# A change to a kernel

A Trainium2 kernel in raw Bass. Each change is traced through the code before it is run; then its result is given, and at the end why.

## The inputs

From the reference program:

~~~python
kernel_name = 'mk_early_fusion_d1_tok_img768_r4_1ec06c'
~~~

The reference program's inputs, by name, type and shape:

~~~text
x: float32 [32, 3, 224, 224]
txt: float32 [32, 77, 192]
L0_tok_W: float32 [192, 768]
L0_tok_b: float32 [192]
L0_attn_qkv_w: float32 [576, 192]
L0_attn_proj_w: float32 [192, 192]
L0_attn_proj_b: float32 [192]
L0_attn_rpe_w: float32 [16, 8]
L0_ffn_w1: float32 [512, 192, 16]
L0_ffn_w2: float32 [192, 512, 16]
~~~

## The kernel

This version passes the check below. Parts that the changes do not touch are left out, as marked.

~~~python
from contextlib import ExitStack
import numpy as np
import concourse.bass as bass
from concourse import mybir
F32 = mybir.dt.float32
F16 = mybir.dt.float16
I32 = mybir.dt.int32
ALU = mybir.AluOpType
ACT = mybir.ActivationFunctionType
AX_X = mybir.AxisListType.X
P = 128
B = 32
N_IMG = 196
N_TXT = 77
N = N_IMG + N_TXT
C = 192
H = 12
D = C // H
HC = C // 2
KP = 6
GRID = int(N ** 0.5)
NG = GRID * GRID
SKIP = N - NG
TT = 91
NT = N // TT
HID = 512
HB = HID // P
NCP = 16
# ... lines 29 to 31 left out
NX = N + 4
GW = 2 * N
ATT_TILES = 27
S_BUF = 3
E_BUF = 4
SLOTS = (12, 16, 16)
NSLOT = sum(SLOTS)
N_CONST = 16 * 10
SLOT0 = (0, 12, 28)
MAGIC = 1.5 * 2.0 ** 23
H_KNOT = 8.0 / 13.0
XSCALE = 1.0 / (4.0 * H_KNOT)
XBIAS = (4.0 / H_KNOT + 3.0) / 4.0 - 0.5
XLO, XHI = -0.5, 19.0 / 4.0 - 0.5
EPS = 1e-5
VS = 8192.0
EXP_BITS = 0x7F800000
QSCALE = D ** -0.5
N_CD, N_CA = 21, 9
W1_PIECE, W2_PIECE = 4, 8
N_PIECE = 24 // W1_PIECE + NCP * HB // W2_PIECE
N_WEXP = 6
N_LN = 9
N_FIX = 3 * 24 + 3
def att_tile(u):
    g, r = divmod(u, 9)
    return (4 * g + r // 2, r % 2) if r < 8 else (g, None)
def fixes_before(u):
    g, r = divmod(u, 9)
    return g * 25 + 3 * r
JOBS = ([("tok", t) for t in range(NT)] + [("yT", t) for t in range(NT)] + [("qk", j) for j in range(4)]
        + [("v", t) for t in range(NT)] + [("oT", t) for t in range(3)] + [("proj", t) for t in range(NT)]
        + [("zT", t) for t in range(NT)])
JOB = {job: j for j, job in enumerate(JOBS)}
EVAC_BY = {"tok": "dve", "yT": "act", "qk": "act", "v": "act", "oT": "act", "proj": "dve", "zT": "act"}
def evac_engine(job):
    if job[0] == "qk" and job[1] >= 2:
        return "dve"
    return EVAC_BY[job[0]]
def evac_count(j):
    e = evac_engine(JOBS[j])
    return e, sum(evac_engine(x) == e for x in JOBS[:j + 1])
N_EVAC = {e: sum(evac_engine(x) == e for x in JOBS) for e in ("act", "dve")}
def plan_front():
    s = [(("tok", t), 2.0) for t in range(NT)] + [(("ln", 0), 5.0)]
    s += [(("yT", t), 0.7) for t in range(NT)] + [(("qk", j), 1.0) for j in range(4)]
    s += [(("v", t), 0.7) for t in range(NT)]
    for u in range(ATT_TILES + 2):
        if u < ATT_TILES:
            s.append((("scores", u), 0.8))
        if 1 <= u <= ATT_TILES:
            s.append((("pT", u - 1), 0.4))
        if u >= 2:
            s.append((("pv", u - 2), 0.8))
    s.append((("norm", 0), 3.0))
    s += [(("oT", t), 0.5) for t in range(3)] + [(("proj", t), 0.7) for t in range(NT)]
    s += [(("ln", 1), 5.0)] + [(("zT", t), 0.5) for t in range(NT)]
    return s
def plan_prep(g):
    order = ["d0", "d1", "d2", "a0", "a1", "a2", "a3", "d3", "d4", "a4", "d5", "d6", "d7", "d8", "d9",
             "d10", "d11", "d12", "a5", "d13", "a6", "d14", "d15", "a7", "d16", "a8", "d17", "d18", "d19", "d20"]
    return [(("prep", g, o), 0.4) for o in order]
def plan_back():
    s = plan_prep(0)
    s += [(("slot", 0, k), 2.7) for k in range(SLOTS[0])]
    s += [(("hidden", b), 0.5) for b in range(HB)] + plan_prep(1)
    for k in range(SLOTS[1]):
        s.append((("slot", 1, k), 1.15))
        if k == 2:
            s += plan_prep(2)
    s += [(("slot", 2, k), 1.15) for k in range(SLOTS[2])]
    s += [(("ffn_out", 0), 0.5)] + [(("res", t), 0.5) for t in range(NT)]
    return s
def merge(front, back):
    tf, tb = sum(w for _, w in front), sum(w for _, w in back)
    keyed, at = [], 0.0
    for n, (s, w) in enumerate(front):
        keyed.append((at / tf, 1, n, s, "f"))
        at += w
    at = 0.0
    for n, (s, w) in enumerate(back):
        keyed.append((at / tb, 0, n, s, "b"))
        at += w
    return [(side, s) for _, _, _, s, side in sorted(keyed, key=lambda k: k[:3])]
def plan_body(has_front, has_back):
    f = plan_front() if has_front else []
    b = plan_back() if has_back else []
    m = merge(f, b)
    return m + ([("f", ("keep", 0))] if has_front else [])
def build(nc, xT, txt, tok_w, tok_b, wqkv, wproj, proj_b, rpe, w1, w2, ident_in, mask_in, small_in, sel_in, out):
    with ExitStack() as ctx:
        def sb(name, shape, dt=F32):
            return ctx.enter_context(nc.sbuf_tensor(name, shape, dt))
        def sem(name):
            return ctx.enter_context(nc.semaphore(name))
# ... lines 127 to 138 left out
        small = sb("small", [P, 8])
        x_sb = sb("x_sb", [P, KP, N_IMG])
        h_sb = sb("h_sb", [TT, NT, C])
# ... lines 142 to 146 left out
        yT = sb("yT", [HC, 2, N])
# ... lines 148 to 152 left out
        pT = sb("pT_sb", [TT, 2, 3 * P])
# ... lines 154 to 158 left out
        oT = yT
        x1 = sb("x1", [P, GW])
        x2 = sb("x2", [P, HB, N])
        vtmp = sb("vtmp", [P, 4, GW])
        val = sb("val", [P, 2, 4, 2, GW], F16)
        idx = sb("idx", [P, 2, 4, GW], F16)
# ... lines 165 to 168 left out
        g_ = sb("g_", [P, GW])
        ta = sb("ta", [P, GW])
        ty = sb("ty", [P, GW])
        mask = sb("mask", [P, 2, GW], F16)
        basis = sb("basis", [P, E_BUF, 2, GW], F16)
        yf = sb("yf", [P, 2, N])
        o_sb = sb("o_sb", [TT, NT, C])
        pf = [ctx.enter_context(nc.psum_tensor(f"pf{b}", [P, 512], F32)) for b in range(HB)]
        ps = [ctx.enter_context(nc.psum_tensor(f"ps{b}", [P, 512], F32)) for b in range(2)]
        pt = ctx.enter_context(nc.psum_tensor("pt", [P, 512], F32))
        po = ctx.enter_context(nc.psum_tensor("po", [P, 512], F32))
# ... lines 180 to 189 left out
        s_wlo = sem("s_wlo")
# ... lines 191 to 198 left out
        s_ln = sem("s_ln")
        s_var = sem("s_var")
        s_rstd = sem("s_rstd")
        s_hb = sem("s_hb")
        s_dup = sem("s_dup")
        s_keep = sem("s_keep")
# ... lines 205 to 215 left out
        s_cd = sem("s_cd")
        s_ca = sem("s_ca")
        s_basis = sem("s_basis")
# ... lines 219 to 221 left out
        s_rT = sem("s_rT")
        s_res = sem("s_res")
        def wait(eng, s, value):
            if isinstance(value, int) and value <= 0:
                return
            eng.wait_ge(s, value)
        def first(img):
            return isinstance(img, int) and img == 0
        def apart(eng):
            eng.nop(nofuse=True)
        def wait_job(eng, img, j):
            e, n = evac_count(j)
            wait(eng, s_evac[e], img * N_EVAC[e] + n)
# ... lines 235 to 243 left out
        def stage(n, src):
            flat = val[:, n % 2, :, :, :].rearrange("p a b c -> p (a b c)").bitcast(F32)
            a, b = src.shape[1:]
            return flat[:, 0:a * b].rearrange("p (a b) -> p a b", a=a)
        def cols(t):
            return slice(TT * t, TT * t + TT)
        block = ctx.enter_context(nc.Block())
        def run(eng, do_front, do_back, between=None):
            def body(i, has_front, has_back):
                for side, step in plan_body(has_front, has_back):
                    if side == "f":
                        do_front(i, step)
                    else:
                        do_back(i - 1, step)
            body(0, True, False)
            if between:
                between()
            body(1, True, True)
            with eng.Fori(2, B) as i:
                body(i, True, True)
            body(B, False, True)
        @block.sync
        def _(eng):
            for dst, src in ((tokw_sb, tok_w), (tokb_sb, tok_b), (wqkv_sb, wqkv), (wproj_sb, wproj),
                             (projb_sb, proj_b), (rpe_sb, rpe), (ident, ident_in), (masks, mask_in), (small, small_in),
                             (sel, sel_in)):
                dst_ap = dst[tuple(slice(None) for _ in dst.shape)]
                eng.dma_start(dst_ap, src).then_inc(s_const, 16)
            def load(i):
                eng.dma_start(x_sb[:, :, :], xT[i]).then_inc(s_x, 16)
            def load_txt(i):
                eng.dma_start(h_sb[TT - N_TXT:TT, 2, :], txt[i]).then_inc(s_txt, 16)
            load(0)
            load_txt(0)
            eng.dma_start(w1_32[:, :, :], w1).then_inc(s_wffn, 16)
            eng.dma_start(w2_32[:, :, :], w2).then_inc(s_wffn, 16)
            def body(i, has_next, has_back):
                if has_next:
                    eng.wait_ge(s_job, (i - 1) * len(JOBS) + NT)
                    load(i)
                    eng.wait_ge(s_keep, i)
                    load_txt(i)
                if has_back:
                    eng.wait_ge(s_res, (i - 1) * NT)
                    eng.dma_start(out[i - 2].rearrange("(t p) c -> p t c", p=TT), o_sb[:, :, :]).then_inc(s_out, 16)
            body(1, True, False)
            with eng.Fori(2, B) as i:
                body(i, True, True)
            body(B, False, True)
            body(B + 1, False, True)
            eng.wait_ge(s_out, 16 * B)
        @block.tensor
        def _(eng):
# ... lines 297 to 411 left out
            def back(i, step):
                kind = step[0]
                if kind == "slot":
                    _, g, k = step
                    n = SLOT0[g] + k
                    eng.wait_ge(s_basis, i * NSLOT + n + 1)
                    e = basis[:, n % E_BUF, :, :]
                    if g == 0 and k == 0:
                        wait(eng, s_ffn, i * 2)
                        wait(eng, s_res, i * NT)
                    if g == 1 and k == 0:
                        eng.wait_ge(s_hid, i * HB + 2)
                    for half in range(2):
                        hi, lo = (e[:, x, N * half:N * half + N] for x in range(2))
                        if g == 0:
                            c = 2 * k + half
                            for b in range(HB):
                                w_hi = w1_16[:, c, P * b:P * b + P]
                                w_lo = w1_16[:, c, HID + P * b:HID + P * b + P]
                                products = ((w_hi, hi), (w_hi, lo), (w_lo, hi))
                                for n_, (w, x) in enumerate(products):
                                    mm = nc.tensor.matmul(pf[b][:, 0:N], w, x, start=(c == 0 and n_ == 0),
                                                          stop=(c == 23 and n_ == 2))
                        else:
                            c = k * HB + 2 * (g - 1) + half
                            start, stop = g == 1 and k == 0 and half == 0, g == 2 and k == 15 and half == 1
                            w_hi, w_lo, w_both = (w2_16[:, c, P * x:P * x + P] for x in range(3))
                            products = ((0, w_hi, hi, start, False), (0, w_hi, lo, False, False),
                                        (0, w_lo, hi, False, stop), (1, w_both, hi, start, False),
                                        (1, w_both, lo, False, stop))
                            for m, w, x, first_mm, last_mm in products:
                                mm = nc.tensor.matmul(pf[m][:, 0:N], w, x, start=first_mm, stop=last_mm)
                    mm.then_inc(s_slot, 1)
                elif kind == "res":
                    t = step[1]
                    eng.wait_ge(s_ffn, i * 2 + 2)
                    eng.wait_ge(s_hid, i * HB + HB)
                    if t == 2:
                        eng.wait_ge(s_res, i * NT + 1)
                    dst = pf[2 + t % 2]
                    nc.tensor.matmul(dst[0:TT, 0:P], yf[:, 0, cols(t)], ident[:, :], start=True, stop=True)
                    mm = nc.tensor.matmul(dst[0:TT, P:C], yf[:, 1, cols(t)], sel[:, :], start=True, stop=True)
                    mm.then_inc(s_rT, 1)
            eng.wait_ge(s_const, N_CONST)
            run(eng, front, back, lambda: eng.wait_ge(s_wlo, N_PIECE))
        @block.scalar
        def _(eng):
            act = nc.scalar.activation
            def front(i, step):
# ... lines 461 to 474 left out
                elif kind == "oT":
# ... lines 476 to 478 left out
                    else:
                        act(oT[:, :, 0:SKIP], src[0:HC, 0:2 * P].rearrange("p (c n) -> p c n", c=2)[:, :, 0:SKIP],
                            ACT.Copy).then_inc(s_evac["act"], 1)
                elif kind == "zT":
                    if t == 0:
                        wait(eng, s_cd, (i - 1) * 3 * N_CD + 3)
                    act(x1[:, :].rearrange("p (c n) -> p c n", c=2)[:, :, cols(t)],
                        src[:, 0:2 * TT].rearrange("p (c n) -> p c n", c=2), ACT.Copy,
                        bias=XBIAS, scale=XSCALE).then_inc(s_evac["act"], 1)
                elif kind == "scores":
                    u = t
# ... lines 490 to 494 left out
                elif kind == "pT":
                    u = t
                    eng.wait_ge(s_ptr, i * ATT_TILES + u + 1)
                    if u >= 2:
                        eng.wait_ge(s_pv, i * ATT_TILES + u - 1)
                    act(pT[:, u % 2, :], pt[0:TT, 0:3 * P], ACT.Copy).then_inc(s_ptc, 1)
            def back(i, step):
                kind = step[0]
                if kind == "prep" and step[2][0] == "a":
                    g, o = step[1], int(step[2][1:])
                    base_d, base_a = (i * 3 + g) * N_CD, (i * 3 + g) * N_CA
                    s0, e1, e0, s1 = (vtmp[:, m, :] for m in range(4))
                    if o == 0:
                        eng.wait_ge(s_cd, base_d + 3)
                        act(ta[:, :], g_[:, :], ACT.Abs, scale=4.0).then_inc(s_ca, 1)
                    elif o == 1:
                        eng.wait_ge(s_ca, base_a + 1)
                        act(e0, ta[:, :], ACT.Copy, scale=-VS, bias=VS).then_inc(s_ca, 1)
                    elif o == 2:
                        act(s0, ta[:, :], ACT.Square, scale=-1.0, bias=1.0).then_inc(s_ca, 1)
                    elif o == 3:
                        act(ty[:, :], ta[:, :], ACT.Abs, scale=-1.0, bias=1.0).then_inc(s_ca, 1)
                    elif o == 4:
                        eng.wait_ge(s_cd, base_d + 5)
                        act(s1, e1, ACT.Square, scale=4.0).then_inc(s_ca, 1)
                    else:
                        m, d_op = ((0, 13), (2, 14), (3, 16), (1, 17))[o - 5]
                        eng.wait_ge(s_cd, base_d + d_op)
                        act(val[:, g % 2, m, 0, :], vtmp[:, m, :], ACT.Copy).then_inc(s_ca, 1)
                elif kind == "hidden":
                    b = step[1]
                    if b == 0:
                        eng.wait_ge(s_slot, i * NSLOT + SLOTS[0])
                        eng.wait_ge(s_cd, i * 3 * N_CD + 3)
                    act(x2[:, b, :], pf[b][:, 0:N], ACT.Identity, scale=wback[:, 0:1],
                        bias=small[:, 7:8]).then_inc(s_hid, 1)
                elif kind == "ffn_out":
                    eng.wait_ge(s_slot, (i + 1) * NSLOT)
                    wait(eng, s_rT, i * NT)
                    for m in range(2):
                        act(yf[:, m, :], pf[m][:, 0:N], ACT.Copy, scale=wback[:, 1:2]).then_inc(s_ffn, 1)
# ... lines 536 to 546 left out
            run(eng, front, back)
        @block.vector
        def _(eng):
            ve = nc.vector
            def front(i, step):
# ... lines 552 to 561 left out
                elif kind == "ln":
# ... lines 563 to 570 left out
                    for m in range(NT):
                        eng.wait_ge(s_ln, base + m + 1)
                        apart(eng)
                        ve.bn_aggr(mv[:, m, :], stats[:, m, :]).then_inc(s_ln, 1)
                    eng.wait_ge(s_rstd, i * 2 + t + 1)
                    if t == 1:
                        wait_job(eng, i, JOB[("yT", NT - 1)])
                    else:
                        if not first(i):
# ... lines 580 to 628 left out
                elif kind == "proj":
                    if t == 0:
                        eng.wait_ge(s_hb, i + 1)
                    ve.tensor_tensor(h_sb[:, t, :], src[0:TT, 0:C], h_sb[:, t, :], ALU.add).then_inc(s_evac["dve"], 1)
            def back(i, step):
                kind = step[0]
                if kind == "prep" and step[2][0] == "d":
# ... lines 636 to 639 left out
                    V = [vtmp[:, m, :] for m in range(4)]
                    s0, e1, e0, s1 = V
                    I = [idx[:, st, m, :] for m in range(4)]
                    ts, stt, tt = ve.tensor_scalar, ve.scalar_tensor_tensor, ve.tensor_tensor
                    if o == 0:
                        if g == 0:
                            wait_job(eng, i, JOB[("zT", NT - 1)])
                        else:
                            eng.wait_ge(s_hid, i * HB + 2 * g)
                        op = ts(x4, x4, XLO, XHI, ALU.max, ALU.min)
                    elif o == 1:
                        eng.wait_ge(s_cd, d + 1)
                        op = ts(I[0], x4, MAGIC, MAGIC, ALU.add, ALU.subtract)
                    elif o == 2:
                        eng.wait_ge(s_cd, d + 2)
                        op = tt(g_[:, :], x4, I[0], ALU.subtract)
                    elif o == 3:
                        eng.wait_ge(s_cd, d + 3)
                        op = ts(e1, g_[:, :], -0.25, 0.25, ALU.max, ALU.min)
                    elif o == 4:
                        eng.wait_ge(s_cd, d + 4)
                        op = stt(e1, e1, 2.0, g_[:, :], ALU.mult, ALU.subtract)
                    elif o in (5, 6, 7):
                        m = o - 4
                        op = stt(I[m], g_[:, :], 0.25 * m - 0.5, I[0], ALU.is_ge, ALU.add)
                    elif o == 8:
                        eng.wait_ge(s_ca, a + 4)
                        op = stt(ty[:, :], ty[:, :], -1.5, s0, ALU.add, ALU.mult)
                    elif o == 9:
                        op = stt(e0, s0, -3.0, e0, ALU.add, ALU.mult)
                    elif o == 10:
                        eng.wait_ge(s_cd, d + 9)
                        op = ts(ta[:, :], ty[:, :], -2.0 * VS, VS, ALU.mult, ALU.add)
                    elif o == 11:
                        op = ts(ty[:, :], ty[:, :], 2.0 * VS, 2.0 * VS, ALU.mult, ALU.add)
                    elif o == 12:
                        eng.wait_ge(s_cd, d + 11)
                        op = tt(V[0], ta[:, :], e0, ALU.subtract)
                    elif o == 13:
                        op = tt(V[2], ta[:, :], e0, ALU.add)
                    elif o == 14:
                        eng.wait_ge(s_ca, a + 5)
                        op = stt(e1, s1, -3.0, e1, ALU.add, ALU.mult)
                    elif o == 15:
                        eng.wait_ge(s_cd, d + 15)
                        op = stt(V[3], e1, 4.0 * VS, ty[:, :], ALU.mult, ALU.add)
                    elif o == 16:
                        op = stt(V[1], e1, -4.0 * VS, ty[:, :], ALU.mult, ALU.add)
                    else:
                        m = (0, 2, 3, 1)[o - 17]
                        eng.wait_ge(s_ca, a + 6 + o - 17)
                        op = tt(val[:, st, m, 1, :], V[m], val[:, st, m, 0, :], ALU.subtract)
                    op.then_inc(s_cd, 1)
                elif kind == "slot":
                    _, g, k = step
                    n = SLOT0[g] + k
                    st = g % 2
                    if k == 0:
                        eng.wait_ge(s_cd, (i * 3 + g + 1) * N_CD)
                    wait(eng, s_slot, i * NSLOT + n - E_BUF + 1)
                    e = basis[:, n % E_BUF, :, :]
                    mk = mask[:, n % 2, :]
                    parts = []
                    if g == 0:
                        for half in range(2):
                            c = 2 * k + half
                            if c < NCP:
                                m, scal, x0 = c % 4, float(c // 4 + (c % 4 > 0)), 0
                            else:
                                m, x0 = (c - NCP) % 4, N
                                base = 2 * ((c - NCP) // 4) + (m > 0)
                                scal = small[:, base:base + 1]
                            parts.append((slice(N * half, N * half + N), slice(x0, x0 + N), m, scal))
                    else:
                        m = k % 4
                        parts.append((slice(0, GW), slice(0, GW), m, float(k // 4 + (m > 0))))
# ... lines 716 to 762 left out
            run(eng, front, back)
        @block.gpsimd
        def _(eng):
            gp = nc.gpsimd
            def front(i, step):
                kind, t = step
                if kind == "ln":
                    base = (i * 2 + t) * N_LN
                    eng.wait_ge(s_ln, base + 6)
                    apart(eng)
                    gp.tensor_scalar(rstd[:, :], mv[:, :, 1], EPS, 1.0, ALU.add, ALU.mult).then_inc(s_var, 1)
                    eng.wait_ge(s_var, i * 2 + t + 1)
                    gp.tensor_tensor(rstd[:, :], rstd[:, :], small[0:TT, 6:7].broadcast_to([TT, NT]),
                                     ALU.pow).then_inc(s_rstd, 1)
                    if t == 0:
                        eng.wait_ge(s_ln, base + 9)
                        gp.tensor_tensor(h_sb[:, :, :], h_sb[:, :, :],
                                         projb_sb[:, :].unsqueeze(1).broadcast_to([TT, NT, C]),
                                         ALU.add).then_inc(s_hb, 1)
                    else:
                        for m in range(NT):
                            eng.wait_ge(s_ln, base + 6 + m + 1)
                            apart(eng)
                            gp.tensor_copy(z[:, m, C:256], z[:, m, P:C]).then_inc(s_dup, 1)
                elif kind == "keep":
                    wait(eng, s_res, i * NT)
                    apart(eng)
                    gp.tensor_copy(hres[:, :, :], h_sb[:, :, :]).then_inc(s_keep, 1)
            def back(i, step):
                pass
            eng.wait_ge(s_wmax, 2)
            gp.partition_all_reduce(wmax[:, 2:4], wmax[:, 0:2], P, bass.bass_isa.ReduceOp.max).then_inc(s_wall, 1)
            eng.wait_ge(s_const, N_CONST)
            run(eng, front, back)
def _bucket():
    alpha, beta, gamma = 1.9, 3.8, 15.2
    co = np.stack(np.meshgrid(np.arange(GRID), np.arange(GRID), indexing="ij"), -1).reshape(-1, 2).astype(np.float64)
    dis = np.round(np.sqrt(((co[:, None] - co[None]) ** 2).sum(-1)))
    far = np.minimum(np.round(alpha + np.log(np.maximum(dis, 1e-9) / alpha) / np.log(gamma / alpha) * (beta - alpha)),
                     beta).astype(np.int64)
    return np.where(dis <= alpha, np.round(dis).astype(np.int64), far)
def _constants():
# ... lines 805 to 808 left out
        for m, w, at in ((1, W1, 0), (2, W2, W1)):
# ... lines 810 to 812 left out
    small = np.zeros((P, 8), np.float32)
    for n in range(4):
        small[:64, n], small[64:, n] = n, n + 1
# ... lines 816 to 819 left out
    sel = np.tile(np.eye(64, dtype=np.float32), (2, 1))
    return np.eye(P, dtype=np.float32), masks, small, sel
def kernel(x, txt, L0_tok_W, L0_tok_b, L0_attn_qkv_w, L0_attn_proj_w, L0_attn_proj_b, L0_attn_rpe_w, L0_ffn_w1,
# ... lines 823 to 826 left out
    x, txt, tw, tb, qkv, pw, pb, rw, w1, w2 = (np.asarray(a) for a in (
        x, txt, L0_tok_W, L0_tok_b, L0_attn_qkv_w, L0_attn_proj_w, L0_attn_proj_b, L0_attn_rpe_w, L0_ffn_w1,
        L0_ffn_w2))
# ... lines 830 to 836 left out
    ident, masks, small, sel = _constants()
    arrays = {
# ... lines 839 to 841 left out
        "rpe": c(np.tile(rw, (HC // D, 1))), "w1": c(w1l), "w2": c(w2l), "ident_in": ident, "mask_in": masks,
# ... lines 843 to 845 left out
    args = [nc.dram_tensor(n, v.shape, mybir.dt.from_np(v.dtype), kind="ExternalInput").ap() for n, v in arrays.items()]
    out = nc.dram_tensor("out", (B, N, C), F32, kind="ExternalOutput").ap()
# ... lines 848 to 851 left out
~~~

## The check

Each version is built for the chip and then run in the instruction-level simulator with its race detector on. The run must end, and the outputs must be finite and agree with the reference within bounds. A version can fail by a data race, a semaphore race, a deadlock, NaN or inf, wrong values, a read of memory that it has not written, or a refusal by the build. The simulator fills memory that was never written with NaN and refuses most reads of bytes that still belong to an earlier tile.

## Change 1, to the kernel above

~~~diff
--- before.py
+++ after.py
@@ -32,13 +32,14 @@
 NX = N + 4
 GW = 2 * N
 ATT_TILES = 27
+HOP = 0.2
 S_BUF = 3
 E_BUF = 4
 SLOTS = (12, 16, 16)
 NSLOT = sum(SLOTS)
 N_CONST = 16 * 10
 SLOT0 = (0, 12, 28)
-MAGIC = 1.5 * 2.0 ** 23
+IDX0 = 1536.0
 H_KNOT = 8.0 / 13.0
 XSCALE = 1.0 / (4.0 * H_KNOT)
 XBIAS = (4.0 / H_KNOT + 3.0) / 4.0 - 0.5
@@ -47,7 +48,7 @@
 VS = 8192.0
 EXP_BITS = 0x7F800000
 QSCALE = D ** -0.5
-N_CD, N_CA = 21, 9
+N_CD, N_CA, N_CP = 11, 15, 4
 W1_PIECE, W2_PIECE = 4, 8
 N_PIECE = 24 // W1_PIECE + NCP * HB // W2_PIECE
 N_WEXP = 6
@@ -72,52 +73,144 @@
     e = evac_engine(JOBS[j])
     return e, sum(evac_engine(x) == e for x in JOBS[:j + 1])
 N_EVAC = {e: sum(evac_engine(x) == e for x in JOBS) for e in ("act", "dve")}
-def plan_front():
-    s = [(("tok", t), 2.0) for t in range(NT)] + [(("ln", 0), 5.0)]
-    s += [(("yT", t), 0.7) for t in range(NT)] + [(("qk", j), 1.0) for j in range(4)]
-    s += [(("v", t), 0.7) for t in range(NT)]
-    for u in range(ATT_TILES + 2):
-        if u < ATT_TILES:
-            s.append((("scores", u), 0.8))
-        if 1 <= u <= ATT_TILES:
-            s.append((("pT", u - 1), 0.4))
-        if u >= 2:
-            s.append((("pv", u - 2), 0.8))
-    s.append((("norm", 0), 3.0))
-    s += [(("oT", t), 0.5) for t in range(3)] + [(("proj", t), 0.7) for t in range(NT)]
-    s += [(("ln", 1), 5.0)] + [(("zT", t), 0.5) for t in range(NT)]
-    return s
-def plan_prep(g):
-    order = ["d0", "d1", "d2", "a0", "a1", "a2", "a3", "d3", "d4", "a4", "d5", "d6", "d7", "d8", "d9",
-             "d10", "d11", "d12", "a5", "d13", "a6", "d14", "d15", "a7", "d16", "a8", "d17", "d18", "d19", "d20"]
-    return [(("prep", g, o), 0.4) for o in order]
-def plan_back():
-    s = plan_prep(0)
-    s += [(("slot", 0, k), 2.7) for k in range(SLOTS[0])]
-    s += [(("hidden", b), 0.5) for b in range(HB)] + plan_prep(1)
-    for k in range(SLOTS[1]):
-        s.append((("slot", 1, k), 1.15))
-        if k == 2:
-            s += plan_prep(2)
-    s += [(("slot", 2, k), 1.15) for k in range(SLOTS[2])]
-    s += [(("ffn_out", 0), 0.5)] + [(("res", t), 0.5) for t in range(NT)]
-    return s
-def merge(front, back):
-    tf, tb = sum(w for _, w in front), sum(w for _, w in back)
-    keyed, at = [], 0.0
-    for n, (s, w) in enumerate(front):
-        keyed.append((at / tf, 1, n, s, "f"))
-        at += w
-    at = 0.0
-    for n, (s, w) in enumerate(back):
-        keyed.append((at / tb, 0, n, s, "b"))
-        at += w
-    return [(side, s) for _, _, _, s, side in sorted(keyed, key=lambda k: k[:3])]
+PREP = {
+    "d0": [], "a0": ["d0"], "d1": ["a0"], "a1": ["d0"], "a2": ["d0"], "a3": ["d0"], "a4": ["d1"],
+    "a5": ["a4"], "a6": ["a4"], "a7": ["a4"], "d2": ["d1"], "d3": ["d2"], "a8": ["d3"],
+    "d4": ["a7"], "d5": ["a5", "a6"], "a9": ["d4"], "d6": ["a9", "d5"], "d7": ["d6"], "a10": ["d4"],
+    "d8": ["a8"], "d9": ["d8", "a10"], "d10": ["d9"], "a11": ["d6"], "a12": ["d7"], "a13": ["d9"], "a14": ["d10"],
+    "p0": ["a11"], "p1": ["a12"], "p2": ["a13"], "p3": ["a14"],
+}
+PREP_US = {"d0": 0.35, "d2": 0.35}
+def tasks(has_front, has_back):
+    t = {}
+    def add(eng, step, us, *needs):
+        t[eng, step] = (us, [n for n in needs if n is not None])
+    if has_front:
+        def job(step, us, evac_us, *needs):
+            j = JOB[step]
+            before = JOBS[j - 3] if j >= 3 else None
+            add("pe", step, us, before and (evac_engine(before), before), *needs)
+            add(evac_engine(step), step, evac_us, ("pe", step))
+        for n in range(NT):
+            job(("tok", n), 1.9, 0.35)
+        for n in range(2):
+            src = "tok" if n == 0 else "proj"
+            add("dve", ("ln", n), 2.0, *[("dve", (src, m)) for m in range(NT)])
+            add("pool", ("ln", n), 1.2, ("dve", ("ln", n)))
+            add("dve", ("lnb", n), 0.9, ("pool", ("ln", n)), ("pe", ("yT", NT - 1)) if n else None)
+            add("pool", ("lnb", n), 1.5, ("dve", ("lnb", n)))
+        for n in range(NT):
+            job(("yT", n), 0.3, 0.3, ("dve", ("lnb", 0)))
+        y = ("act", ("yT", NT - 1))
+        for n in range(4):
+            job(("qk", n), 0.95, 0.8, y)
+        for n in range(NT):
+            job(("v", n), 0.7, 0.35, y)
+        qkv = [(evac_engine(x), x) for x in JOBS[JOB["qk", 0]:JOB["v", NT - 1] + 1]]
+        for u in range(ATT_TILES):
+            skip = att_tile(u)[1] is None
+            add("pe", ("scores", u), 1.9 if skip else 0.5, *(qkv if u == 0 else []),
+                ("act", ("scores", u - 2)) if u >= 2 else None)
+            add("dve", ("scores", u), 0.8 if skip else 1.45, ("pe", ("scores", u)))
+            add("act", ("scores", u), 0.5, ("dve", ("scores", u)), ("pe", ("pT", u - S_BUF)) if u >= S_BUF else None)
+            add("pe", ("pT", u), 0.5, ("act", ("scores", u)), ("act", ("pT", u - 1)) if u else None)
+            add("act", ("pT", u), 0.5, ("pe", ("pT", u)), ("pe", ("pv", u - 2)) if u >= 2 else None)
+            add("pe", ("pv", u), 1.2 if skip else 0.75, ("act", ("pT", u)),
+                ("dve", ("pv", u - 1)) if u and u % 9 == 0 else None)
+            if u % 9 == 8:
+                add("dve", ("pv", u), 0.2, ("pe", ("pv", u)))
+        last = ATT_TILES - 1
+        add("dve", ("norm", 0), 1.3, ("dve", ("pv", last)))
+        for n in range(3):
+            job(("oT", n), 0.4, 0.4, ("dve", ("norm", 0)))
+        for n in range(NT):
+            job(("proj", n), 0.7, 0.35, *[("act", ("oT", m)) for m in range(3)], ("pool", ("lnb", 0)))
+        for n in range(NT):
+            job(("zT", n), 0.3, 0.4, ("dve", ("lnb", 1)), ("pool", ("lnb", 1)))
+            if has_back:
+                e, x = "act", ("zT", n)
+                t[e, x][1].extend([("dve", ("prep", 0, "d1")), ("act", ("prep", 0, "a3"))])
+        add("pool", ("keep", 0), 2.1, *[("dve", ("proj", n)) for n in range(NT)],
+            *([("dve", ("res", n)) for n in range(NT)] if has_back else []))
+    if has_back:
+        name = {"d": "dve", "a": "act", "p": "pool"}
+        for g in range(3):
+            for o, needs in PREP.items():
+                e = name[o[0]]
+                first = []
+                if o == "d0" and g:
+                    first = [("act", ("hidden", b)) for b in range(2 * g)]
+                if o == "a0" and g == 2:
+                    first = [("dve", ("slot", 0, SLOTS[0] - 1))]
+                if o == "a4" and g:
+                    first = [("pool", ("prep", g - 1, f"p{m}")) for m in range(4)]
+                add(e, ("prep", g, o), {"d": PREP_US.get(o, 0.65), "a": 0.65, "p": 1.2}[o[0]], *first,
+                    *[(name[x[0]], ("prep", g, x)) for x in needs])
+            for k in range(SLOTS[g]):
+                n = SLOT0[g] + k
+                gp = next(((h, n - E_BUF - SLOT0[h]) for h in (2, 1, 0) if n - E_BUF >= SLOT0[h]), None)
+                ready = [(name[x[0]], ("prep", g, x)) for x in ("p0", "p1", "p2", "p3", "a1", "a2", "a3")] if k == 0 else []
+                add("dve", ("slot", g, k), 0.95 if g == 0 else 0.85, ("pe", ("slot", *gp)) if gp else None,
+                    ("dve", ("slot", g, k - 1)) if k else None, *ready)
+                add("pe", ("slot", g, k), 2.75 if g == 0 else 1.15, ("dve", ("slot", g, k)),
+                    ("act", ("hidden", 1)) if g == 1 and k == 0 else None)
+        for b in range(HB):
+            add("act", ("hidden", b), 0.45, ("pe", ("slot", 0, SLOTS[0] - 1)), ("act", ("hidden", b - 1)) if b else None)
+        add("act", ("ffn_out", 0), 0.8, ("pe", ("slot", 2, SLOTS[2] - 1)), ("act", ("hidden", HB - 1)))
+        for n in range(NT):
+            add("pe", ("res", n), 0.9, ("act", ("ffn_out", 0)), ("dve", ("res", n - 2)) if n >= 2 else None)
+            add("dve", ("res", n), 0.35, ("pe", ("res", n)))
+    return t
 def plan_body(has_front, has_back):
-    f = plan_front() if has_front else []
-    b = plan_back() if has_back else []
-    m = merge(f, b)
-    return m + ([("f", ("keep", 0))] if has_front else [])
+    t = tasks(has_front, has_back)
+    follows = {k: [] for k in t}
+    for k, (_, needs) in t.items():
+        for n in needs:
+            follows[n].append(k)
+    rest = {}
+    def way(k):
+        if k not in rest:
+            rest[k] = t[k][0] + HOP + max((way(f) for f in follows[k]), default=0.0)
+        return rest[k]
+    for k in t:
+        way(k)
+    seq = {k: n for n, k in enumerate(t)}
+    chains = {}
+    for k in t:
+        e, step = k
+        kind = (e, step[0]) if step[0] not in ("prep", "slot") else (e, step[0])
+        if step[0] == "prep" or (e != "pe" and step in JOB):
+            kind = (e, "job" if step in JOB else "prep")
+        chains.setdefault(kind, []).append(k)
+    for (e, kind), ks in chains.items():
+        if kind == "job":
+            ks.sort(key=lambda k: JOB[k[1]])
+        elif kind == "prep":
+            ks.sort(key=lambda k: (k[1][1], int(k[1][2][1:])))
+    pe_jobs = sorted((k for k in t if k[0] == "pe" and k[1] in JOB), key=lambda k: JOB[k[1]])
+    if pe_jobs:
+        chains["pe", "jobs"] = pe_jobs
+    before = {k: list(needs) for k, (_, needs) in t.items()}
+    for ks in chains.values():
+        for a, b in zip(ks, ks[1:]):
+            before[b].append(a)
+    end, order = {}, []
+    free = {e: 0.0 for e in ("pe", "dve", "act", "pool")}
+    left = set(t)
+    while left:
+        best = None
+        for k in left:
+            if all(n in end for n in before[k]):
+                at = max([free[k[0]]] + [end[n] + (HOP if n[0] != k[0] else 0.0) for n in before[k]])
+                key = (at, -rest[k], seq[k])
+                if best is None or key < best[0]:
+                    best = (key, k)
+        (at, _, _), k = best
+        end[k] = free[k[0]] = at + t[k][0]
+        order.append((at, k))
+        left.discard(k)
+    order.sort(key=lambda x: x[0])
+    return [k for _, k in order], max(end.values())
 def build(nc, xT, txt, tok_w, tok_b, wqkv, wproj, proj_b, rpe, w1, w2, ident_in, mask_in, small_in, sel_in, out):
     with ExitStack() as ctx:
         def sb(name, shape, dt=F32):
@@ -172,6 +265,7 @@
         mask = sb("mask", [P, 2, GW], F16)
         basis = sb("basis", [P, E_BUF, 2, GW], F16)
         yf = sb("yf", [P, 2, N])
+        te = yf[:, :, :].rearrange("p a b -> p (a b)")
         o_sb = sb("o_sb", [TT, NT, C])
         pf = [ctx.enter_context(nc.psum_tensor(f"pf{b}", [P, 512], F32)) for b in range(HB)]
         ps = [ctx.enter_context(nc.psum_tensor(f"ps{b}", [P, 512], F32)) for b in range(2)]
@@ -215,6 +309,7 @@
         s_on = sem("s_on")
         s_cd = sem("s_cd")
         s_ca = sem("s_ca")
+        s_cp = sem("s_cp")
         s_basis = sem("s_basis")
         s_slot = sem("s_slot")
         s_hid = sem("s_hid")
@@ -247,14 +342,15 @@
             return flat[:, 0:a * b].rearrange("p (a b) -> p a b", a=a)
         def cols(t):
             return slice(TT * t, TT * t + TT)
+        plans = {which: plan_body(*which)[0] for which in ((True, False), (True, True), (False, True))}
         block = ctx.enter_context(nc.Block())
-        def run(eng, do_front, do_back, between=None):
+        def run(me, eng, do_front, do_back, between=None):
             def body(i, has_front, has_back):
-                for side, step in plan_body(has_front, has_back):
-                    if side == "f":
+                for name, step in plans[has_front, has_back]:
+                    if name == me and step[0] in ("prep", "slot", "hidden", "ffn_out", "res"):
+                        do_back(i - 1, step)
+                    elif name == me:
                         do_front(i, step)
-                    else:
-                        do_back(i - 1, step)
             body(0, True, False)
             if between:
                 between()
@@ -453,7 +549,7 @@
                     mm = nc.tensor.matmul(dst[0:TT, P:C], yf[:, 1, cols(t)], sel[:, :], start=True, stop=True)
                     mm.then_inc(s_rT, 1)
             eng.wait_ge(s_const, N_CONST)
-            run(eng, front, back, lambda: eng.wait_ge(s_wlo, N_PIECE))
+            run("pe", eng, front, back, lambda: eng.wait_ge(s_wlo, N_PIECE))
         @block.scalar
         def _(eng):
             act = nc.scalar.activation
@@ -481,7 +577,7 @@
                             ACT.Copy).then_inc(s_evac["act"], 1)
                 elif kind == "zT":
                     if t == 0:
-                        wait(eng, s_cd, (i - 1) * 3 * N_CD + 3)
+                        wait(eng, s_cd, (i - 1) * 3 * N_CD + 2)
                     act(x1[:, :].rearrange("p (c n) -> p c n", c=2)[:, :, cols(t)],
                         src[:, 0:2 * TT].rearrange("p (c n) -> p c n", c=2), ACT.Copy,
                         bias=XBIAS, scale=XSCALE).then_inc(s_evac["act"], 1)
@@ -500,32 +596,46 @@
                     act(pT[:, u % 2, :], pt[0:TT, 0:3 * P], ACT.Copy).then_inc(s_ptc, 1)
             def back(i, step):
                 kind = step[0]
-                if kind == "prep" and step[2][0] == "a":
+                if kind == "prep":
                     g, o = step[1], int(step[2][1:])
-                    base_d, base_a = (i * 3 + g) * N_CD, (i * 3 + g) * N_CA
+                    d, a, p = (i * 3 + g) * N_CD, (i * 3 + g) * N_CA, (i * 3 + g) * N_CP
                     s0, e1, e0, s1 = (vtmp[:, m, :] for m in range(4))
-                    if o == 0:
-                        eng.wait_ge(s_cd, base_d + 3)
+                    x4 = x1[:, :] if g == 0 else x2[:, 2 * (g - 1):2 * g, :].rearrange("p a b -> p (a b)")
+                    if o <= 3:
+                        eng.wait_ge(s_cd, d + 1)
+                        act(idx[:, g % 2, o, :], x4, ACT.Copy, bias=IDX0 - 0.25 * o).then_inc(s_ca, 1)
+                    elif o == 4:
+                        eng.wait_ge(s_cd, d + 2)
+                        wait(eng, s_cp, p)
                         act(ta[:, :], g_[:, :], ACT.Abs, scale=4.0).then_inc(s_ca, 1)
-                    elif o == 1:
-                        eng.wait_ge(s_ca, base_a + 1)
-                        act(e0, ta[:, :], ACT.Copy, scale=-VS, bias=VS).then_inc(s_ca, 1)
-                    elif o == 2:
-                        act(s0, ta[:, :], ACT.Square, scale=-1.0, bias=1.0).then_inc(s_ca, 1)
-                    elif o == 3:
-                        act(ty[:, :], ta[:, :], ACT.Abs, scale=-1.0, bias=1.0).then_inc(s_ca, 1)
-                    elif o == 4:
-                        eng.wait_ge(s_cd, base_d + 5)
+                    elif o in (5, 6, 7):
+                        eng.wait_ge(s_ca, a + 5)
+                        if o == 5:
+                            act(e0, ta[:, :], ACT.Copy, scale=-VS, bias=VS).then_inc(s_ca, 1)
+                        elif o == 6:
+                            act(s0, ta[:, :], ACT.Square, scale=-1.0, bias=1.0).then_inc(s_ca, 1)
+                        else:
+                            act(ty[:, :], ta[:, :], ACT.Abs, scale=-1.0, bias=1.0).then_inc(s_ca, 1)
+                    elif o == 8:
+                        eng.wait_ge(s_cd, d + 4)
                         act(s1, e1, ACT.Square, scale=4.0).then_inc(s_ca, 1)
+                    elif o == 9:
+                        eng.wait_ge(s_cd, d + 5)
+                        act(ta[:, :], ty[:, :], ACT.Copy, scale=-2.0 * VS, bias=VS).then_inc(s_ca, 1)
+                    elif o == 10:
+                        eng.wait_ge(s_cd, d + 5)
+                        if g == 0:
+                            wait(eng, s_rT, i * NT)
+                        act(te[:, :], ty[:, :], ACT.Copy, scale=2.0 * VS, bias=2.0 * VS).then_inc(s_ca, 1)
                     else:
-                        m, d_op = ((0, 13), (2, 14), (3, 16), (1, 17))[o - 5]
-                        eng.wait_ge(s_cd, base_d + d_op)
+                        m, d_op = ((0, 7), (2, 8), (3, 10), (1, 11))[o - 11]
+                        eng.wait_ge(s_cd, d + d_op)
                         act(val[:, g % 2, m, 0, :], vtmp[:, m, :], ACT.Copy).then_inc(s_ca, 1)
                 elif kind == "hidden":
                     b = step[1]
                     if b == 0:
                         eng.wait_ge(s_slot, i * NSLOT + SLOTS[0])
-                        eng.wait_ge(s_cd, i * 3 * N_CD + 3)
+                        eng.wait_ge(s_cd, i * 3 * N_CD + 2)
                     act(x2[:, b, :], pf[b][:, 0:N], ACT.Identity, scale=wback[:, 0:1],
                         bias=small[:, 7:8]).then_inc(s_hid, 1)
                 elif kind == "ffn_out":
@@ -544,7 +654,7 @@
                 for part, hi, _ in parts:
                     op = act(hi, st[:, :, part], ACT.Copy)
                 op.then_inc(s_whi, 1)
-            run(eng, front, back)
+            run("act", eng, front, back)
         @block.vector
         def _(eng):
             ve = nc.vector
@@ -572,6 +682,7 @@
                         eng.wait_ge(s_ln, base + m + 1)
                         apart(eng)
                         ve.bn_aggr(mv[:, m, :], stats[:, m, :]).then_inc(s_ln, 1)
+                elif kind == "lnb":
                     eng.wait_ge(s_rstd, i * 2 + t + 1)
                     if t == 1:
                         wait_job(eng, i, JOB[("yT", NT - 1)])
@@ -632,14 +743,13 @@
                     ve.tensor_tensor(h_sb[:, t, :], src[0:TT, 0:C], h_sb[:, t, :], ALU.add).then_inc(s_evac["dve"], 1)
             def back(i, step):
                 kind = step[0]
-                if kind == "prep" and step[2][0] == "d":
+                if kind == "prep":
                     g, o = step[1], int(step[2][1:])
                     d, a = (i * 3 + g) * N_CD, (i * 3 + g) * N_CA
                     st = g % 2
                     x4 = x1[:, :] if g == 0 else x2[:, 2 * (g - 1):2 * g, :].rearrange("p a b -> p (a b)")
                     V = [vtmp[:, m, :] for m in range(4)]
                     s0, e1, e0, s1 = V
-                    I = [idx[:, st, m, :] for m in range(4)]
                     ts, stt, tt = ve.tensor_scalar, ve.scalar_tensor_tensor, ve.tensor_tensor
                     if o == 0:
                         if g == 0:
@@ -648,54 +758,43 @@
                             eng.wait_ge(s_hid, i * HB + 2 * g)
                         op = ts(x4, x4, XLO, XHI, ALU.max, ALU.min)
                     elif o == 1:
-                        eng.wait_ge(s_cd, d + 1)
-                        op = ts(I[0], x4, MAGIC, MAGIC, ALU.add, ALU.subtract)
+                        eng.wait_ge(s_ca, a + 1)
+                        op = stt(g_[:, :], idx[:, st, 0, :], -IDX0, x4, ALU.add, ALU.subtract)
                     elif o == 2:
                         eng.wait_ge(s_cd, d + 2)
-                        op = tt(g_[:, :], x4, I[0], ALU.subtract)
+                        wait(eng, s_cp, (i * 3 + g) * N_CP)
+                        op = ts(e1, g_[:, :], -0.25, 0.25, ALU.max, ALU.min)
                     elif o == 3:
                         eng.wait_ge(s_cd, d + 3)
-                        op = ts(e1, g_[:, :], -0.25, 0.25, ALU.max, ALU.min)
+                        op = stt(e1, e1, 2.0, g_[:, :], ALU.mult, ALU.subtract)
                     elif o == 4:
-                        eng.wait_ge(s_cd, d + 4)
-                        op = stt(e1, e1, 2.0, g_[:, :], ALU.mult, ALU.subtract)
-                    elif o in (5, 6, 7):
-                        m = o - 4
-                        op = stt(I[m], g_[:, :], 0.25 * m - 0.5, I[0], ALU.is_ge, ALU.add)
+                        eng.wait_ge(s_ca, a + 8)
+                        op = stt(ty[:, :], ty[:, :], -1.5, s0, ALU.add, ALU.mult)
+                    elif o == 5:
+                        op = stt(e0, s0, -3.0, e0, ALU.add, ALU.mult)
+                    elif o == 6:
+                        eng.wait_ge(s_ca, a + 10)
+                        eng.wait_ge(s_cd, d + 6)
+                        op = tt(V[0], ta[:, :], e0, ALU.subtract)
+                    elif o == 7:
+                        op = tt(V[2], ta[:, :], e0, ALU.add)
                     elif o == 8:
-                        eng.wait_ge(s_ca, a + 4)
-                        op = stt(ty[:, :], ty[:, :], -1.5, s0, ALU.add, ALU.mult)
+                        eng.wait_ge(s_ca, a + 9)
+                        op = stt(e1, s1, -3.0, e1, ALU.add, ALU.mult)
                     elif o == 9:
-                        op = stt(e0, s0, -3.0, e0, ALU.add, ALU.mult)
+                        eng.wait_ge(s_ca, a + 11)
+                        eng.wait_ge(s_cd, d + 9)
+                        op = stt(V[3], e1, -4.0 * VS, te[:, :], ALU.mult, ALU.add)
                     elif o == 10:
-                        eng.wait_ge(s_cd, d + 9)
-                        op = ts(ta[:, :], ty[:, :], -2.0 * VS, VS, ALU.mult, ALU.add)
-                    elif o == 11:
-                        op = ts(ty[:, :], ty[:, :], 2.0 * VS, 2.0 * VS, ALU.mult, ALU.add)
-                    elif o == 12:
-                        eng.wait_ge(s_cd, d + 11)
-                        op = tt(V[0], ta[:, :], e0, ALU.subtract)
-                    elif o == 13:
-                        op = tt(V[2], ta[:, :], e0, ALU.add)
-                    elif o == 14:
-                        eng.wait_ge(s_ca, a + 5)
-                        op = stt(e1, s1, -3.0, e1, ALU.add, ALU.mult)
-                    elif o == 15:
-                        eng.wait_ge(s_cd, d + 15)
-                        op = stt(V[3], e1, 4.0 * VS, ty[:, :], ALU.mult, ALU.add)
-                    elif o == 16:
-                        op = stt(V[1], e1, -4.0 * VS, ty[:, :], ALU.mult, ALU.add)
-                    else:
-                        m = (0, 2, 3, 1)[o - 17]
-                        eng.wait_ge(s_ca, a + 6 + o - 17)
-                        op = tt(val[:, st, m, 1, :], V[m], val[:, st, m, 0, :], ALU.subtract)
+                        op = stt(V[1], e1, 4.0 * VS, te[:, :], ALU.mult, ALU.add)
                     op.then_inc(s_cd, 1)
                 elif kind == "slot":
                     _, g, k = step
                     n = SLOT0[g] + k
                     st = g % 2
                     if k == 0:
-                        eng.wait_ge(s_cd, (i * 3 + g + 1) * N_CD)
+                        eng.wait_ge(s_ca, (i * 3 + g + 1) * N_CA)
+                        eng.wait_ge(s_cp, (i * 3 + g + 1) * N_CP)
                     wait(eng, s_slot, i * NSLOT + n - E_BUF + 1)
                     e = basis[:, n % E_BUF, :, :]
                     mk = mask[:, n % 2, :]
@@ -704,15 +803,15 @@
                         for half in range(2):
                             c = 2 * k + half
                             if c < NCP:
-                                m, scal, x0 = c % 4, float(c // 4 + (c % 4 > 0)), 0
+                                m, scal, x0 = c % 4, IDX0 + c // 4, 0
                             else:
                                 m, x0 = (c - NCP) % 4, N
-                                base = 2 * ((c - NCP) // 4) + (m > 0)
+                                base = (c - NCP) // 4
                                 scal = small[:, base:base + 1]
                             parts.append((slice(N * half, N * half + N), slice(x0, x0 + N), m, scal))
                     else:
                         m = k % 4
-                        parts.append((slice(0, GW), slice(0, GW), m, float(k // 4 + (m > 0))))
+                        parts.append((slice(0, GW), slice(0, GW), m, IDX0 + k // 4))
                     for to, at, m, scal in parts:
                         op = ve.tensor_scalar(mk[:, to], idx[:, st, m, at], scal, None, ALU.is_equal)
                     op.then_inc(s_mask, 1)
@@ -760,7 +859,7 @@
                                           ALU.subtract)
                     op.then_inc(s_ones, 1)
             ve.memset(v[:, :, :, D], 1.0).then_inc(s_ones, 1)
-            run(eng, front, back)
+            run("dve", eng, front, back)
         @block.gpsimd
         def _(eng):
             gp = nc.gpsimd
@@ -774,6 +873,8 @@
                     eng.wait_ge(s_var, i * 2 + t + 1)
                     gp.tensor_tensor(rstd[:, :], rstd[:, :], small[0:TT, 6:7].broadcast_to([TT, NT]),
                                      ALU.pow).then_inc(s_rstd, 1)
+                elif kind == "lnb":
+                    base = (i * 2 + t) * N_LN
                     if t == 0:
                         eng.wait_ge(s_ln, base + 9)
                         gp.tensor_tensor(h_sb[:, :, :], h_sb[:, :, :],
@@ -789,11 +890,15 @@
                     apart(eng)
                     gp.tensor_copy(hres[:, :, :], h_sb[:, :, :]).then_inc(s_keep, 1)
             def back(i, step):
-                pass
+                _, g, o = step
+                m = (0, 2, 3, 1)[int(o[1:])]
+                eng.wait_ge(s_ca, (i * 3 + g) * N_CA + 12 + int(o[1:]))
+                gp.tensor_tensor(val[:, g % 2, m, 1, :], vtmp[:, m, :], val[:, g % 2, m, 0, :],
+                                 ALU.subtract).then_inc(s_cp, 1)
             eng.wait_ge(s_wmax, 2)
             gp.partition_all_reduce(wmax[:, 2:4], wmax[:, 0:2], P, bass.bass_isa.ReduceOp.max).then_inc(s_wall, 1)
             eng.wait_ge(s_const, N_CONST)
-            run(eng, front, back)
+            run("pool", eng, front, back)
 def _bucket():
     alpha, beta, gamma = 1.9, 3.8, 15.2
     co = np.stack(np.meshgrid(np.arange(GRID), np.arange(GRID), indexing="ij"), -1).reshape(-1, 2).astype(np.float64)
@@ -811,8 +916,8 @@
             masks[:, t, at:at + w] = rows[:, j0:j0 + w] == m
             assert (rows == m).sum() == masks[:, t, at:at + w].sum()
     small = np.zeros((P, 8), np.float32)
-    for n in range(4):
-        small[:64, n], small[64:, n] = n, n + 1
+    for n in range(2):
+        small[:64, n], small[64:, n] = IDX0 + 2 * n, IDX0 + 2 * n + 1
     par = (np.arange(P) // D) % 2
     small[:, 4], small[:, 5] = QSCALE * (par == 0), QSCALE * (par == 1)
     small[:, 6] = -0.5
~~~

### Trace

**Step 1. The diff, hunk by hunk.**
- Constants: `HOP` added; `MAGIC` becomes `IDX0 = 1536.0`; `N_CD, N_CA, N_CP = 11, 15, 4`.
- Planning: `plan_front`, `plan_prep`, `plan_back` and `merge` give way to `PREP`, `tasks` and a list scheduler. The trailing `+ [("f", ("keep", 0))]` goes, and `keep` becomes a scheduled Pool task.
- `te`, a flat view of `yf`; semaphore `s_cp`.
- `run` takes an engine name and filters `plans`.
- ScalarE: waits of `zT` and `hidden` go from +3 to +2; prep becomes 15 ops, writing `idx`, `ta`, `e0`, `s0`, `ty`, `s1`, `te`, `val` hi.
- VectorE: `ln` splits into `ln` and `lnb`; prep becomes 11 ops; slot 0 of a group waits on `s_ca` and `s_cp`; masks compare against `IDX0 + ...`.
- GpSimd: `ln` splits likewise; `back` writes the `val` lo half.
- `small[:, 0:2]` holds `IDX0 + 2n` and `IDX0 + 2n + 1`.

**Step 2. Index arithmetic.** Does `act(idx[..., o, :], x4, ACT.Copy, bias=IDX0 - 0.25 * o)` give the old masks? fp16 has spacing 1 between 1024 and 2048, so the store rounds `x - 0.25*o` to an integer offset by 1536. The old code held `I[0] + (g >= 0.25m - 0.5)` and compared with `k//4 + (m > 0)`. For m=1, x=2.6: the old I0=3, g=-0.4, is_ge -0.25 false, 3, matching k//4=2; the new round(2.35)=2 matches 1536+2. For c=20, `base` is 1, and `small` holds 1538 and 1539, where the old columns 2 gave 2 and 3. The values agree.

**Step 3. Sign of `g_`.** The new d1 is `(idx - IDX0) - x4`, the negative of the old. `ta` takes Abs, so it is unaffected. `e1 = 2*clamp(g) - g` is odd and flips; d9 and d10 swap to `-4.0 * VS` and `4.0 * VS`, restoring it. This closes.

**Step 4. Prep semaphores, g=0 of the first image (d=a=p=0).** a0 waits `s_cd` 1; d1 waits `s_ca` 1; a4 waits `s_cd` 2; a5..a7 wait `s_ca` 5; d2 and d3 wait 2 and 3; a8 waits `s_cd` 4; d4 waits `s_ca` 8; a9 and a10 wait `s_cd` 5; d6 waits `s_ca` 10 and `s_cd` 6; d8 waits `s_ca` 9; d9 waits `s_ca` 11 and `s_cd` 9; a11..a14 wait `s_cd` 7, 8, 10, 11; p0..p3 wait `s_ca` 12..15. The slot waits 15 and 4. Each producer precedes its wait.

**Step 5. Reuse of prep buffers.** Can `vtmp` be overwritten while Pool still reads it? Group g=1 has d2 and a4 both waiting `s_cp` 4, which is p3 of g=0; p3 itself waited for a14. For `te`, a10 of g=1 waits `s_cd` 16, past d10 of g=0; a10 of g=0 waits `s_rT` i*3 for the PE reads of `yf`; `ffn_out` waits all slots, which wait `s_ca` in full, hence a14, hence d10. For g=2, `idx[:, 0]` and `val[:, 0]` are rewritten after d0, which waits `s_hid` i*4+4, hence all group 0 slots. All of these are ordered.

**Step 6. `x1` and `x2`.** `zT` waits only for d1 now, while a1..a3 also read `x1`. These sit on ScalarE, and `t[e, x][1].extend([... "a3"])` puts `zT` behind a3 in its program; the wait of a5 for `s_ca` a+5, also ahead of `zT` there, covers a0..a3. `hidden` likewise follows on the same engine, behind an `s_slot` wait that rests on VectorE's full `s_ca` wait.

**Step 7. `keep` in the new order.** The deleted line put `keep` after everything, so on Pool it followed `ln` 1, whose `eng.wait_ge(s_ln, base + 6)` comes after VectorE's statistics, themselves after the `proj` adds in its program. Where does the scheduler place it now? Body 0 has front only, so its needs are just `("dve", ("proj", n))`. Let E be the end of proj 2 on VectorE. VectorE `ln` 1 runs from E to E+2.0, so Pool `ln` 1 can start at E+2.2. `keep` can start at E+0.2, Pool having been idle since `lnb` 0. The scheduler takes the smallest `at`, and `keep` has its own chain `("pool", "keep")`. Pool's program in body 0 is therefore `ln` 0, `lnb` 0, `keep`, `ln` 1, `lnb` 1.

**Step 8. Does `keep` itself wait for `proj`?** A need in `tasks` shapes the order only; it emits no wait. The code of `keep` is `wait(eng, s_res, i * NT)`, `apart(eng)`, `gp.tensor_copy(hres[:, :, :], h_sb[:, :, :])`. With i=0 the value is 0, and `wait` returns at `value <= 0`. `apart` is a nop; it names no semaphore. The last Pool waits before it are `s_ln` base+9 in `lnb` 0, from layer norm 0.

**Step 9. The other side.** VectorE's `proj` does `wait_ge(s_hb, i + 1)` at t=0 and then writes `h_sb[:, t, :]` for t=0,1,2. `s_hb` is incremented by the Pool add in `lnb` 0, the very instruction before `keep`. So Pool reads all of `h_sb` straight after that add, while the three `proj` writes come much later, after attention. Nothing makes Pool wait for `s_evac["dve"]`, and nothing makes `proj` wait for `s_keep`: its printed lines wait only for `s_hb`, plus the job's PSUM wait in unprinted front lines. Even an unseen wait of `proj` on `keep` would only save the wrong, pre-projection residual. The two accesses to `h_sb` are unordered.

**Step 10. Remaining places.** For i ≥ 1 `keep` waits `s_res` i*3, which comes from the back of the same body and names no `proj` of image i. Pool `prep` adds use SBUF operands only, legal for GpSimd. The plan's needs contain the slot, hidden, res and PSUM evacuation waits, so no deadlock shows in the printed lines. Parts of `front` and `back` are left out and are not judged.

**Step 11. Weighing.** The arithmetic and prep handshakes hold. The fault is the moved `keep`: in body 0 it reads `h_sb` with no wait covering the VectorE `proj` writes. It lies on every schedule and occurs in the first image. The stale residual would also give wrong values, but the race detector should meet the unordered accesses first. The forecast is a data race on `h_sb`.

Verdict before the run: it fails with a data race (chance of passing: 4 in 100).

### Result

The version failed with a data race.

~~~text
RaceCondition: Single-core race (core 0)
READ(h_sb) without proper synchronization with prior op WRITE(h_sb) which is Pool instruction #10, but this READ is only synchronized with Pool instructions through #9.
Prior Instruction I-7098 :  PL TensorTensor wait:S[s_ln]>=9 out=[dt.float32@h_sb_set:[[576, 91], [1, 576]]] in=[dt.float32@h_sb_set:[[576, 91], [1, 576]], dt.float32@projb_sb_set:[[192, 91], [0, 3], [1, 192]]] op=AluOpType.add  update:S[s_hb]++1
Current Instruction I-7100 :  PL TensorCopy out=[dt.float32@hres_set:[[576, 91], [1, 576]]] in=[dt.float32@h_sb_set:[[576, 91], [1, 576]]]  update:S[s_keep]++1
~~~

## Trying a fix

Steps 7 to 9 found it: Pool's keep, I-7100, now directly follows the s_hb add, I-7098. The message reports the missing order after Pool #10, the add itself. A wait on proj's last s_evac["dve"] increment also orders that add, through s_hb.

~~~diff
--- before.py
+++ after.py
@@ -887,4 +887,5 @@
                             gp.tensor_copy(z[:, m, C:256], z[:, m, P:C]).then_inc(s_dup, 1)
                 elif kind == "keep":
+                    wait_job(eng, i, JOB[("proj", NT - 1)])
                     wait(eng, s_res, i * NT)
                     apart(eng)
~~~

The new wait asks for i * 8 + 8 increments of s_evac["dve"], so the copy follows all three proj writes and, through s_hb, the Pool add. VectorE reaches proj without needing keep of the same image, and tasks already lists that need, so no deadlock should appear. The main risk is another ordering fault among left-out lines, which the early stop hid. Chance of passing: 76 in 100.

The patched version failed with a data race.

~~~text
RaceCondition: Single-core race (core 0)
WRITE(h_sb) without proper synchronization with prior op READ(h_sb) which is DVE instruction #170, but this WRITE is only synchronized with DVE instructions through #167. The current op is SDMA packets on HWDGE queue of SP (qSPDynamicHW) engines 0,1,2,3,4,5,6,7,8,9,10 (#15 on engine 0).
Prior Instruction I-5173 : DVE BNStats out=[dt.float32@stats_set+12:[[18, 91], [1, 6]]] in=[dt.float32@h_sb_set+384:[[576, 91], [1, 192]]]  update:S[s_ln]++1
Current Instruction I-69 :  SP DMACopy wait:S[s_keep]>=1 out=[dt.float32@h_sb_set+8448:[[576, 77], [1, 192]]] in=[dt.float32@txt_set+14784:[[192, 77], [1, 192]]] queue=qSPDynamicHW mode=Copy oob_is_err=True cce_op=AluOpType.bypass single_packet=False ant_dge_precooked=True  update:S[s_txt]+=16
~~~

### A second try, on top of the first

The first fault is gone, since the run passes I-7100; a second consequence of moving keep now shows. Current I-69 is SP's load_txt(1), waiting s_keep 1. It writes the token rows that prior I-5173, DVE #170, reads in layer norm 1; the order reaches only #167. proj is followed by three BNStats, #168 to #170, so #167 is likely the last proj, which is as far as the new wait_job reaches. Before the change, keep stood behind Pool's lnb 1 work, whose last wait, s_ln base + 9, covers VectorE's statistics and normalization. Dropping the trailing keep lost that. Waiting for that count inside the early keep would deadlock, because Pool must first produce s_rstd. A need on Pool lnb 1 places keep behind those waits, and serves every reader of s_keep.

~~~diff
--- before.py
+++ after.py
@@ -131,5 +131,5 @@
                 e, x = "act", ("zT", n)
                 t[e, x][1].extend([("dve", ("prep", 0, "d1")), ("act", ("prep", 0, "a3"))])
-        add("pool", ("keep", 0), 2.1, *[("dve", ("proj", n)) for n in range(NT)],
+        add("pool", ("keep", 0), 2.1, ("pool", ("lnb", 1)), *[("dve", ("proj", n)) for n in range(NT)],
             *([("dve", ("res", n)) for n in range(NT)] if has_back else []))
     if has_back:
~~~

Pool's program now has ln 1, lnb 1, then keep, so s_keep again implies 18 s_ln increments per image and all layer norm reads of h_sb. The need adds no cycle, since lnb 1 does not depend on keep, and the wait on proj stays satisfied. Later bodies and the rewritten prep have not yet been exercised; an ordering fault in left-out lines there remains the main risk. Chance of passing: 77 in 100.

The patched version passed the check.

The pass confirms that both reported races are gone. The patched version was not run on a chip. It cures the fault but over-orders: `keep` again follows Pool's `lnb` 1 copies and gives up its early place. The `wait_job` then looks redundant, untested alone. A wait on `s_ln` before `load_txt` is another place to mend. That `s_ln` base+9 covers normalization rests on left-out lines. Steps 7 to 9 blamed the `proj` pair, not the reported one.

## Why change 1 failed

The check's rule decides the first message: a Pool read needs a wait that covers the prior Pool write, or an explicit drain, and program order alone does not count. In image 0 `keep` had none, since its `s_res` value is 0 and `apart` is a nop. In the passing kernel Pool's `ln` 1 waits on `s_ln` stood between; VectorE met them after `proj`, which had waited on `s_hb`.

The second message has its own rule: a DMA may overwrite bytes that another engine reads only when the waits before it cover every such earlier read. Of other engines' work, `s_keep` promises `load_txt` only what Pool had waited for before the copy.

A chip would be harmed by both gaps: Pool could copy `h_sb` before the projection was added, and the text load could overwrite rows still being read. For the reported Pool pair alone, both on 91 partitions, the cross-core stale read on the Trainium skill's page "GPSIMD Engine Reference" is not shown to apply.

The trace in hindsight. Steps 7 and 8 decided it: `keep` moves ahead of `ln` 1 and carries no wait in image 0.

The blamed pair is not the reported one. Step 11's "no wait covering the VectorE `proj` writes" is a true fault with the same cause, but the message names the Pool add. Step 9 saw that add as "the very instruction before `keep`" and did not test it. The first try's `wait_job` removed both.

Step 10 is wrong in "Pool `prep` adds": the operation is `ALU.subtract`.

The trace did not follow what `s_keep` had guaranteed to `load_txt`, and the first try did not either; its run showed that race. Step 9 leaned on left-out front lines for the PSUM wait. The failing run stopped before it could test steps 2 to 6; the patched version keeps those lines and passes.

To carry over. When a scheduler moves an instruction earlier on its engine, list every wait it used to follow, then check that the waits which remain cover every earlier write of what it reads, on other engines and on its own GpSimd queue, and every earlier access of what it writes. Check also what waiters on its semaphore still need.
